# A change to a kernel

A Trainium2 kernel in raw Bass. Each change is traced through the code before it is run; then its result is given, and at the end why.

## The inputs

From the reference program:

~~~python
kernel_name = 'mk_adaln_d1_jaxref_r4_60af2d'
~~~

The reference program's inputs, by name, type and shape:

~~~text
L0_attn_x: float32 [4, 2048, 256]
L0_attn_Wq: float32 [256, 256]
L0_attn_Wk: float32 [256, 256]
L0_attn_Wv: float32 [256, 256]
L0_attn_Wo: float32 [256, 256]
L0_attn_bo: float32 [256]
L0_attn_proj: float32 [16, 64, 16]
L0_ffn_router_prob: float32 [4, 512, 4]
L0_ffn_norm_w: float32 [256]
L0_ffn_norm_b: float32 [256]
L0_ffn_q_w: float32 [256, 256]
L0_ffn_q_b: float32 [256]
L0_ffn_k_w: float32 [256, 256]
L0_ffn_k_b: float32 [256]
L0_ffn_v_w: float32 [256, 256]
L0_ffn_v_b: float32 [256]
L0_ffn_o_w: float32 [256, 256]
L0_ffn_o_b: float32 [256]
L0_c: float32 [4, 256]
L0_wmod: float32 [256, 1536]
~~~

## The kernel

This version passes the check below. Parts that the changes do not touch are left out, as marked.

~~~python
from contextlib import ExitStack
import concourse.bass as bass
from concourse import mybir
F32 = mybir.dt.float32
F32R = mybir.dt.float32r
ALU = mybir.AluOpType
ACT = mybir.ActivationFunctionType
AX = mybir.AxisListType
P = 128
# ... lines 10 to 15 stand in the diff
class Chain:
    def __init__(self, eng, sem):
        self.eng, self.sem, self.base, self.n, self.outer = eng, sem, 0, 0, []
    def __call__(self, ins):
        ins.then_inc(self.sem, 1)
        self.n += 1
        self.eng.wait_ge(self.sem, self.base + self.n)
    def enter(self, i, per):
        self.outer.append((self.base, self.n, per))
        self.base, self.n = self.base + self.n + i * per, 0
    def leave(self, trips):
        assert self.n == self.outer[-1][2], self.n
        self.base, n, per = self.outer.pop()
        self.n = n + per * trips
def adaln_block(nc, x, Wq, Wk, Wv, Wo, bo, proj, norm_w, norm_b, q_w, q_b, k_w, k_b, v_w, v_b, o_w, o_b,
                cond, wmod, out):
    B, T, D = x.shape
    NH, NM, DK = proj.shape
    H2N, EXPERTS = 8, 4
    DH = D // H2N
    KD = D // P
    NT, NC = T // P, T // CH
    GR = NH * NM // P
    assert NC == EXPERTS and NT == NC * TPC and KD == 2 and GR == 8
    PHI = 1.0 / NM ** 0.5
    QS = 1.0 / DK ** 0.5
# ... lines 42 to 44 left out
    slot_of = {e: s for s, e in enumerate(expert)}
# ... lines 46 to 53 left out
    STEPS = KT // 2
    MAXU = TPC * NC
    SLOTS = len(stages) * STEPS
# ... lines 57 to 68 left out
    k_scr = nc.dram_tensor("k_scr", (2, D, T), F32, kind="Internal").ap()
    q_scr = nc.dram_tensor("q_scr", (2, D, T), F32, kind="Internal").ap()
    one_scr = nc.dram_tensor("one_scr", (KS6, T), F32, kind="Internal").ap()
    with ExitStack() as ctx:
        def sb(name, shape, dt=F32, stack=ctx):
            return stack.enter_context(nc.sbuf_tensor(name, shape, dt))
        def sem(name):
            return ctx.enter_context(nc.semaphore(name))
        X = sb("X", [P, NT, D])
        W1T = sb("W1T", [P, 2, KD, 2 * D], F32R)
# ... lines 79 to 84 left out
        PB = sb("PB", [P, 2, 2, CH], F32R)
# ... lines 86 to 88 left out
        COLS = sb("COLS", [P, 4, KD])
        COLM = sb("COLM", [P, 2, 2])
        QBS = sb("QBS", [P, KD])
        ident = sb("ident", [P, P])
# ... lines 93 to 96 left out
        VE = sb("VE", [P, NT])
# ... lines 98 to 100 left out
        WN = sb("WN", [P, 8, KD, D], stack=s0)
        PN = sb("PN", [P, GR, P], stack=s0)
        WM = sb("WM", [P, KD, 6 * D], stack=s0)
        CT = sb("CT", [P, KD, B], stack=s0)
        CE = sb("CE", [P, KD, B], stack=s0)
        SC = sb("SC", [P, KD, B], stack=s0)
        SCB = sb("SCB", [P, KD, B, P], stack=s0)
        GS = sb("GS", [P, 2, 2, D], stack=s0)
        s0.close()
        s1 = ExitStack()
        QOP = sb("QOP", [97, QS6, CH], F32R, stack=s1)
        KOP = sb("KOP", [97, KS6, T], F32R, stack=s1)
        CS = sb("CS", [2 * DH, 2, CH], stack=s1)
        s1.close()
        PHIQ = sb("PHIQ", [P, GR, T])
        s2 = ExitStack()
        XH = sb("XH", [P, 2, D], stack=s2)
        HT = sb("HT", [P, KD, P], stack=s2)
        HTR = sb("HTR", [P, 2, KD, P], F32R, stack=s2)
        QK = sb("QK", [P, 2 * D], stack=s2)
        SQ = sb("SQ", [P, 2 * D], stack=s2)
        N2 = sb("N2", [P, 2, 2 * NH], stack=s2)
# ... lines 123 to 129 stand in the diff
        VE1, RSTD1 = sb("VE1", [P, 2], stack=s2), sb("RSTD1", [P, 2], stack=s2)
        s2.close()
        V2 = sb("V2", [P, KT, D])
        s4 = ExitStack()
        SUM = sb("SUM", [P, NC + 1, CH], stack=s4)
        s4.close()
        Hh = sb("Hh", [P, NT, D])
        s5 = ExitStack()
        PR = sb("PR", [P, 2, 2, 2, CH], stack=s5)
        TS0 = sb("TS0", [P, 2, 2, CH], stack=s5)
# ... lines 140 to 148 left out
        s3 = ExitStack()
        NUM = sb("NUM", [P, NC + 1, CH], stack=s3)
        s3.close()
        DENS = sb("DENS", [P, CH])
        KVS = DENS[:].rearrange("p (a j n) -> p a j n", a=2, j=2)
        NUMS = sb("NUMS", [P, 2, CH])
# ... lines 155 to 160 stand in the diff
        def out_ps(e):
            if e == 0:
                return bank(2, 2)
# ... lines 164 to 171 stand in the diff
                   one_set one_st k_one am am_rd mxt shift0 shift1 shift2 shift3 shift4 shift5
                   sc_b ex pv psum_t den2 cs_up c_out pool_own rcp at at_last base ops fin st0 st1 st2 st3 fin_n dve_own""".split()
        S = {n: sem(n) for n in names}
        q_in = [S[f"q_in{i}"] for i in range(QS6)]
        shift = [S[f"shift{i}"] for i in range(QS6)]
        block = ctx.enter_context(nc.Block())
# ... lines 178 to 181 left out
        def slot(s):
            return slice(s * TPC, (s + 1) * TPC)
# ... lines 184 to 201 left out
        def wait_all(eng, *waits):
            for s_, value in waits:
                eng.wait_ge(s_, value)
        @block.sync
        def _(sp):
            for w, src in enumerate((Wq, Wk, Wv, Wo, q_w, k_w, v_w, o_w)):
                sp.dma_start(WN[:, w], src.rearrange("(e p) d -> p e d", p=P)).then_inc(S["w_in"], 16)
            sp.dma_start(WM[:], wmod.rearrange("(k p) n -> p k n", p=P)).then_inc(S["c_in"], 16)
            for k in range(KD):
                sp.dma_start(CT[:, k], cond[:, k * P:(k + 1) * P].rearrange("b p -> p b"),
                             allow_slow_non_contiguous=True).then_inc(S["c_in"], 16)
            for dst, src in ((BO, bo), (VB, v_b), (OB, o_b)):
                sp.dma_start(dst[:], src.rearrange("(a n) -> a n", a=1).broadcast_to([P, D])).then_inc(S["vec_in"], 16)
            for n, src in enumerate((norm_w, norm_b, q_b, k_b)):
                sp.dma_start(COLS[:, n], src.rearrange("(k p) -> p k", p=P),
# ... lines 217 to 223 stand in the diff
                sp.dma_start(one_scr[i:i + 1, :].rearrange("o (p n) -> (o p) n", n=DH), ones[0:T // DH, :]
                             ).then_inc(S["one_st"], 16)
            sp.wait_ge(S["one_st"], 16 * KS6)
            def load_x(b, s):
                sp.dma_start(X[:, slot(s)], xv[:, bass.ds(b * NC + expert[s], 1)].rearrange("p o t d -> p (o t) d")
                             ).then_inc(S["x_first" if s == 0 else "x_rest"], 16)
            for s in range(NC):
                load_x(0, s)
            def load_q(b, u):
                h, c = units[u]
                for r, half in ((0, 0), (32, 1), (64, 0)):
                    sp.dma_start(QOP[r:r + DH, u % QS6].bitcast(F32),
                                 q_scr[half, h * DH:(h + 1) * DH, c * CH:(c + 1) * CH]).then_inc(q_in[u % QS6], 16)
            def batch(b, last):
                for s in range(NC):
                    e = expert[s]
                    for n, t in blocks(s):
                        dst, j = (k_scr, t) if t < 2 else (q_scr, t - 2)
                        sp.wait_ge(S["q_lo"], NQ * b + n + 1)
                        for half in range(2):
                            sp.dma_start(dst[half, j * P:(j + 1) * P, e * CH:(e + 1) * CH],
                                         QKS[:, n % 3, half].bitcast(F32)).then_inc(scr[n % 3], 16)
                    n0 = blocks(s)[0][0]
                    wait_all(sp, stored(b, n0), stored(b, n0 + 2))
                    for r, half in ((0, 0), (32, 0), (64, 1)):
                        sp.dma_start(KOP[r:r + DH, 0, e * CH:(e + 1) * CH].bitcast(F32),
                                     k_scr[half, 0:DH, e * CH:(e + 1) * CH]).then_inc(S[f"kf{e}"], 16)
# ... lines 251 to 253 left out
                def load_k(h):
                    for r, half in ((0, 0), (32, 0), (64, 1)):
                        sp.dma_start(KOP[r:r + DH, h % KS6].bitcast(F32),
                                     k_scr[half, h * DH:(h + 1) * DH, :]).then_inc(S[f"k_in{h}"], 16)
                def load_shift(u):
                    sp.wait_ge(S["mxt"], NU * b + u + 1)
                    for g in range(4):
                        dst = QOP[96:97, u % QS6, :].bitcast(F32).rearrange("o (t g n) -> o t g n", t=TPC, g=4)[:, :, g]
                        sp.dma_start(dst, MXT[32 * g:32 * g + TPC, u % 2, :]).then_inc(shift[u % QS6], 16)
# ... lines 263 to 281 left out
                for k, e in enumerate(results):
                    s = slot_of[e]
                    sp.wait_ge(S["fin"], NC * b + k + 1)
                    sp.dma_start(ov[:, bass.ds(b * NC + e, 1)].rearrange("p o t d -> p (o t) d"),
                                 X[:, slot(s)]).then_inc(st[s], 16)
# ... lines 287 to 297 left out
        def _(pool):
            g = nc.gpsimd
            g.memset(PN[:], 0.0).then_inc(S["nb0"], 1)
            g.memset(ident[:], 0.0).then_inc(S["id0"], 1)
            pool.wait_ge(S["id0"], 1)
            g.affine_select(out=ident[:], in_=ident[:], compare_op=ALU.not_equal, fill=1.0, base=0,
# ... lines 304 to 308 left out
            pool.wait_ge(S["setup_ok"], 1)
            def rsqrt_tile(b, t, par):
                wait_all(pool, (S["ve1"], b * NT + t + 1))
                g.tensor_tensor(RSTD1[:, par:par + 1], VE1[:, par:par + 1], minus_half[:, 0:1], ALU.pow
                                ).then_inc(S["rstd1"], 1)
            def low_h(b, t):
# ... lines 315 to 328 stand in the diff
                    wait_all(pool, (S[ready], n))
# ... lines 330 to 339 stand in the diff
                    src = X[:, bass.ds(t, 1)].rearrange("p t d -> p (t d)")
                    g.tensor_tensor(src, src, BOG[:], ALU.add).then_inc(S["xb"], 1)
                    if at < NT - 2:
                        low_h(b, t + 2)
                over_tiles(tile)
                for it in range(NC + 1):
                    if 1 <= it < NC:
                        s = it - 1
                        for op, m, ready, signal in ((ALU.mult, 2, "h2a", "h2m"), (ALU.add, 1, "h2m", "h2")):
                            wait_all(pool, (S[ready], (NC if ready == "h2a" else NC - 1) * b + s + 1))
                            g.tensor_tensor(Hh[:, slot(s)], Hh[:, slot(s)],
                                            MODB[:, bass.ds(b, 1), m, :].broadcast_to([P, TPC, D]), op
                                            ).then_inc(S[signal], 1)
# ... lines 353 to 359 left out
                gate = MODB[:, bass.ds(b, 1), 3, :]
                own_g(g.tensor_tensor(OWG[:], OWT[:], gate.broadcast_to([P, KD, D]), ALU.mult))
                for e in results:
                    s, m = slot_of[e], width[e]
                    own_g(g.tensor_tensor(Hh[:, slot(s), 0:m], Hh[:, slot(s), 0:m], OB[:, 0:m]
                                          .rearrange("p (o d) -> p o d", o=1).broadcast_to([P, TPC, m]), ALU.add))
                    own_g(g.tensor_tensor(Hh[:, slot(s)], Hh[:, slot(s)], gate.broadcast_to([P, TPC, D]), ALU.mult))
                    g.tensor_tensor(X[:, slot(s)], X[:, slot(s)], Hh[:, slot(s)], ALU.add).then_inc(S["base"], 1)
                own_g.leave(B)
                for k in range(SLOTS):
                    stage = stages[k // STEPS]
                    pool.wait_ge(S["ex"], exps(b, k // STEPS, k % STEPS, len(stage) - 1, 1))
                    if k >= PSUMS:
                        pool.wait_ge(S["den2"], SLOTS // 2 * b + (k - PSUMS) // 2 + 1)
                    pair = PR[:, k % 2, 0:len(stage)]
                    g.tensor_tensor(sums(k)[:, 0:len(stage)], pair[:, :, 0], pair[:, :, 1], ALU.add
                                    ).then_inc(S["psum_t"], 1)
                    for i, (z, at) in enumerate(RECIPROCALS):
                        if k == at + 1:
                            rows = min(width[z], P)
                            wait_all(pool, (S["rcp"], TPC * (len(RECIPROCALS) * b + i + 1)))
                            g.tensor_tensor(NUM[0:rows, z], NUM[0:rows, z], SUM[0:rows, z], ALU.mult
# ... lines 382 to 386 left out
        def _(act):
            a = nc.scalar
            act.wait_ge(S["c_in"], 16 * (1 + KD))
            a.activation(CE[:], CT[:], ACT.Exp, scale=-1.0).then_inc(S["sig"], 1)
            act.wait_ge(S["setup_ok"], 1)
            def modulated(b, t, at):
                n = b * NT + t
                waits = [(S["xT"], n + 1)]
                if at >= 1:
                    waits.append((S["qkv"], n))
                wait_all(act, *waits)
                for k in range(KD):
                    a.activation(HT[:, k], bank(5)[:, D + k * P:D + (k + 1) * P], ACT.Identity,
                                 bias=MODC[:, 0, k, bass.ds(b, 1)], scale=MODC[:, 1, k, bass.ds(b, 1)]
                                 ).then_inc(S["hT"], 1)
                    a.activation(HTR[:, 0, k], bank(5)[:, D + k * P:D + (k + 1) * P], ACT.Identity,
                                 bias=MODC[:, 0, k, bass.ds(b, 1)], scale=MODC[:, 1, k, bass.ds(b, 1)]
# ... lines 404 to 410 stand in the diff
            def squares(b, t, at):
# ... lines 412 to 418 stand in the diff
                if at >= 1:
                    act.wait_ge(S["xwq"], n)
# ... lines 421 to 426 stand in the diff
            def query_features(b, t, half):
                wait_all(act, (S["eqt"], 2 * (b * NT + t) + half + 1))
                a.activation(PHIQ[:, half * 4:half * 4 + 4, bass.ds(t * P, P)],
                             bank(6).rearrange("p (g n) -> p g n", g=4), ACT.Copy, bias=FAVOR_EPS * PHI,
                             scale=PHI).then_inc(S["phiq"], 1)
            def prelude(b):
# ... lines 433 to 438 left out
            def batch(b):
                def tile(t, par, at):
                    n = b * NT + t
                    if at >= 1:
                        query_features(b, t - 1, 0)
                    act.wait_ge(S["xk_sb"], n + 1)
                    a.activation(XSK[:], XSK[:], ACT.Exp).then_inc(S["expk"], 1)
                    if at < NT - 1:
                        project(b, t + 1, at + 1)
                    if at < NT - 1:
# ... lines 449 to 462 stand in the diff
                for it in range(NC + 3):
                    if it < NC:
                        g = b * NC + it
                        act.wait_ge(S["den"], g + 1)
                        if it > 0:
# ... lines 468 to 477 left out
                        for i2 in range(2):
                            half = slice(2 * i2, 2 * i2 + 2)
                            src = R[:, half].rearrange("p i j q (h o) -> p (i j q h) o", o=1)
                            a.activation(RB[:, half].rearrange("p i j (g d) -> p (i j g) d", d=DK),
                                         src.broadcast_to([P, 4 * 2 * 4, DK]), ACT.Copy).then_inc(S["rb"], 1)
                    if it >= 3:
                        for n, t in blocks(it - 3):
# ... lines 485 to 490 left out
                            if t >= 2:
                                kw = dict(bias=QBS[:, j:j + 1], scale=SCALE)
                            else:
                                kw = dict(bias=COLS[:, 3, j:j + 1])
                            a.activation(TMP[:, n % 2], bank(2 + n % 2), ACT.Identity, **kw).then_inc(S["q_tmp"], 1)
                            a.activation(QKS[:, n % 3, 0], bank(2 + n % 2), ACT.Identity, **kw).then_inc(S["q_hi"], 1)
                    if 2 <= it < NC + 2:
                        act.wait_ge(S["x2T"], b * NC + it - 1)
                        e = expert[it - 2]
                        for k in range(KD if e == 0 else 1):
                            weight, bias = ((COLM[:, e - 2, 0:1], COLM[:, e - 2, 1:2]) if e >= 2 else
                                            (COLS[:, 0, k:k + 1], COLS[:, 1, k:k + 1]))
                            a.activation(XNT[:, k], bank(k), ACT.Identity, bias=bias, scale=weight
                                         ).then_inc(S["xn_sb"], 1)
                def upper_rows(p):
                    rows = acc_rows(p)
                    act.wait_ge(S["pv"], SLOTS * b + STEPS * (p + 1))
                    if p >= 1:
                        act.wait_ge(S["fin_n"], len(stages) * b + p)
                    a.activation(CS[0:rows, 0], PS[2 * DH:2 * DH + rows, 6, :], ACT.Copy).then_inc(S["cs_up"], 1)
                    act.wait_ge(S["den2"], SLOTS // 2 * b + STEPS // 2 * (p + 1))
                    if p >= 1:
                        act.wait_ge(S["c_out"], len(stages) * b + p)
                    a.activation(CS[0:rows, 1], PS[2 * DH:2 * DH + rows, 7, :], ACT.Copy).then_inc(S["cs_up"], 1)
                for k in range(SLOTS):
                    p, n = k // STEPS, k % STEPS
                    if k >= 2:
                        act.wait_ge(S["pv"], SLOTS * b + k - 1)
                        act.wait_ge(S["psum_t"], SLOTS * b + k - 1)
                    for w in range(len(stages[p])):
                        for q in range(2):
                            act.wait_ge(S["sc_b"], exps(b, p, n, w, q))
                            a.activation(PR[:, k % 2, w, q], bank(score_bank(p, n, w, q)), ACT.Exp
# ... lines 524 to 530 left out
        def finish(dve, v, b, p, j):
            h, c = stages[p][0]
            z = NC if h >= 4 else c
            r, rows = h % 4 * DH, acc_rows(p)
            dve.wait_ge(S["cs_up"], 2 * (len(stages) * b + p) + j + 1)
            dst = (NUM, SUM)[j]
            v.tensor_tensor(dst[r:r + rows, z], PS[0:rows, 6 + j, :], CS[0:rows, j], ALU.add
                            ).then_inc(S[("fin_n", "c_out")[j]], 1)
        @block.vector
        def _(dve):
            v = nc.vector
            own = Chain(dve, S["dve_own"])
            dve.wait_ge(S["sig"], 1)
            own(v.tensor_scalar_add(CE[:], CE[:], 1.0))
            own(v.reciprocal(SC[:], CE[:]))
            own(v.tensor_tensor(SC[:], SC[:], CT[:], ALU.mult))
            for k in range(KD):
                for b in range(B):
                    v.tensor_copy(SCB[:, k, b], SC[:, k, b:b + 1].broadcast_to([P, P])).then_inc(S["sc_ok"], 1)
            dests = [(W1T, 0, QS), (W1T, 1, QS), (WvT, 0, 1.0), (WoT, 0, 1.0),
                     (W2T, 0, 1.0), (W2T, 1, 1.0), (W2T, 2, 1.0), (OWT, 0, 1.0)]
# ... lines 552 to 561 stand in the diff
            for j in range(2):
                dve.wait_ge(S["pT"], j + 1)
                own(v.tensor_copy(PB[:, 0, j], bank(j)))
                own(v.tensor_tensor(PB[:, 1, j], bank(j), PB[:, 0, j].bitcast(F32), ALU.subtract))
            dve.wait_ge(S["wT_sb"], 8)
            dve.wait_ge(S["vec_in"], 16 * 7)
            dve.wait_ge(S["mk0"], 1)
            for e in (2, 3):
                own(v.tensor_copy(COLM[0:width[e], e - 2], COLS[0:width[e], 0:2, 0]))
            own(v.tensor_scalar(QBS[:], COLS[:, 2], SCALE, None, ALU.mult))
            dve.wait_ge(S["mod"], 1)
            fm = bank(2)[:, 0:2 * KD * B].rearrange("p (m k b) -> p m k b", m=2, k=KD)
            own(v.tensor_copy(MODC[:, 0], fm[:, 0]))
            own(v.tensor_scalar(MODC[:, 1], fm[:, 1], 1.0, None, ALU.add))
            for b in range(B):
                dve.wait_ge(S["mod"], b + 2)
                own(v.tensor_copy(MODB[:, b].rearrange("p m d -> p (m d)"), bank(4 + b % 2 * 2, 2)))
                v.tensor_scalar(MODB[:, b, 2], MODB[:, b, 2], 1.0, None, ALU.add).then_inc(S["mod_sb"], 1)
                gate, t0, t1 = MODB[:, b, 0:4:3], GS[:, 0], GS[:, 1]
                own(v.tensor_scalar(t0, gate, 0.0, 2.0, ALU.is_ge, ALU.mult))
                own(v.tensor_scalar(t0, t0, -1.0, None, ALU.add))
                own(v.scalar_tensor_tensor(t1, gate, -1.0, gate, ALU.mult, ALU.max))
                own(v.scalar_tensor_tensor(gate, t1, FLOOR, t0, ALU.max, ALU.mult))
            dve.wait_ge(S["mod_sb"], B)
            v.tensor_copy(VE[:, 0:1], QBS[:, 0:1]).then_inc(S["setup_ok"], 1)
            dve.wait_ge(S["setup_ok"], 1)
            def statistics(tiles, srcs, signal):
                for t, src in zip(tiles, srcs):
                    v.bn_stats(STAT[:, t], src).then_inc(S["dve_own"], 1)
                    own.n += 1
                wait_all(dve, (S["dve_own"], own.base + own.n))
                for t in tiles:
                    v.bn_aggr(MV[:, t], STAT[:, t]).then_inc(S["dve_own"], 1)
                    own.n += 1
                dve.wait_ge(S["dve_own"], own.base + own.n)
                sl = slice(tiles[0], tiles[-1] + 1)
                v.tensor_scalar(VE[:, sl], MV[:, sl, 1], NORM_EPS, None, ALU.add).then_inc(S[signal], 1)
            def centred(dst, src, t):
# ... lines 600 to 657 stand in the diff
                dve.wait_ge(S["kvT"], b + 1)
                kvt = bank(6).rearrange("p (a g n) -> p a g n", a=2, g=GR)
                for half, r in ((0, slice(0, NM)), (1, slice(NM, P))):
                    cols = slice(half * DK, (half + 1) * DK)
                    v.tensor_copy(NW[r, :, cols], kvt[r, 0, :, cols]).then_inc(S["kw_ok"], 1)
                    for j in range(2):
                        c = 2 * j + half
                        v.tensor_copy(DW[r, 4 * j:4 * j + 4, c:c + 1], kvt[r, 1, 4 * j:4 * j + 4, 0:1]
                                      ).then_inc(S["kw_ok"], 1)
                own(v.memset(MXN[:], 0.0))
                def maxima(p0, p1):
                    for p in range(p0, min(p1, NU * MAXU)):
                        u, i, kc = stream[p]
                        dve.wait_ge(S["am"], NU * MAXU * b + p + 1)
                        v.tensor_reduce(MXP[:, u % 2, i, kc:kc + 1], bank(max_bank(p)), AX.X, ALU.max
                                        ).then_inc(S["am_rd"], 1)
                        if p == last_of[u]:
                            dve.wait_ge(S["am_rd"], NU * MAXU * b + p + 1)
                            own(v.tensor_reduce(MXN[:, u % 2, 0:TPC], MXP[:, u % 2], AX.X, ALU.max, negate=True))
# ... lines 677 to 680 left out
                for it in range(NC + 3):
                    g = b * NC + it
                    if it < NC:
# ... lines 684 to 686 left out
                        for j in range(2):
                            v_ins = v.tensor_scalar(R[:, :, j], bank(7).rearrange("p (i q n) -> p i q n", i=TPC, q=4)
                                                    [:, :, :, 2 * j:2 * j + 2], FAVOR_EPS, None, ALU.add)
                            own(v_ins)
                        v.reciprocal(R[:], R[:]).then_inc(S["rec"], 1)
                    if 1 <= it <= NC:
                        dve.wait_ge(S["rstd2"], g)
                        for i in range(TPC):
                            t = (it - 1) * TPC + i
                            v_ins = centred(Hh[:, t], X[:, t], t)
                            if i < TPC - 1:
                                own(v_ins)
                        v_ins.then_inc(S["h2a"], 1)
                    if it < NC:
                        if it > 0:
                            dve.wait_ge(S["yps"], 2 * g)
                        for i2 in range(2):
                            half = slice(i2 * 2 * P, (i2 + 1) * 2 * P)
# ... lines 705 to 716 left out
                    if it >= 3:
                        for n, t in blocks(it - 3):
                            dve.wait_ge(S["q_hi"], NQ * b + n + 1)
                            v.tensor_tensor(QKS[:, n % 3, 1], TMP[:, n % 2], QKS[:, n % 3, 0].bitcast(F32),
                                            ALU.subtract).then_inc(S["q_lo"], 1)
# ... lines 722 to 735 left out
                    if it < NC:
                        if it == 0:
                            dve.wait_ge(S["xb"], NT * (b + 1))
                        for i2 in range(2):
                            dve.wait_ge(S["yps"], 2 * g + i2 + 1)
                            half = slice(it * TPC + 2 * i2, it * TPC + 2 * i2 + 2)
                            v.tensor_tensor(X[:, half], bank(6 + i2).rearrange("p (t d) -> p t d", t=2), X[:, half],
                                            ALU.add).then_inc(S["x1"], 1)
                        dve.wait_ge(S["x1"], 2 * (g + 1))
                        statistics(range(it * TPC, (it + 1) * TPC), [X[:, it * TPC + i] for i in range(TPC)], "ve2")
# ... lines 746 to 750 left out
                dve.wait_ge(S["base"], NC * (b + 1))
                for k in range(SLOTS):
# ... lines 753 to 768 left out
                    for i, e in enumerate(results[:-1]):
# ... lines 770 to 774 left out
            def result(b, k):
                e = results[k]
                s, m = slot_of[e], width[e]
                src = out_ps(e).rearrange("p (t d) -> p t d", t=TPC)
                dve.wait_ge(S["ops"], b * NC + k + 1)
                dve.wait_ge(S["base"], b * NC + k + 1)
                v.tensor_tensor(X[:, slot(s), 0:m], src, X[:, slot(s), 0:m], ALU.add).then_inc(S["fin"], 1)
            def begin(b):
                dve.wait_ge(S["x_first"], 16 * (b + 1))
# ... lines 784 to 797 stand in the diff
                dve.wait_ge(S["fin_n"], len(stages) * (b + 1))
                for q in range(TPC):
                    own(divide_part(NC, q))
# ... lines 801 to 816 stand in the diff
                tail(b, b + 1 if b < B - 1 else None)
        @block.tensor
        def _(pe):
            mm, tr = nc.tensor.matmul, nc.tensor.transpose
            pe.wait_ge(S["id_ok"], 1)
            pe.wait_ge(S["w_in"], 16 * 8)
            for w in range(8):
                for k in range(KD):
                    for e in range(KD):
                        last = tr(bank(w)[:, k * D + e * P:k * D + (e + 1) * P], WN[:, w, e, k * P:(k + 1) * P], ident[:])
                last.then_inc(S["wT"], 1)
            pe.wait_ge(S["pj_in"], 16 * NH)
# ... lines 829 to 835 stand in the diff
            pe.wait_ge(S["wT_sb"], 3)
            for m in range(2):
                for e in range(KD):
                    o = (m * KD + e) * B
                    for k in range(KD):
                        last = mm(bank(2)[:, o:o + B], WM[:, k, m * D + e * P:m * D + (e + 1) * P], SC[:, k],
                                  start=k == 0, stop=k == KD - 1)
            last.then_inc(S["mod"], 1)
            for b in range(B):
                pe.wait_ge(S["wT_sb"], 8)
                if b >= 2:
                    pe.wait_ge(S["mod_sb"], b - 1)
                for q in range(2):
                    for k in range(KD):
                        last = mm(bank(4 + b % 2 * 2 + q), SCB[:, k, b], WM[:, k, (q + 1) * CH:(q + 2) * CH],
# ... lines 851 to 853 left out
            def x_transposes(b, t, par, at):
                n = b * NT + t
                pe.wait_ge(S["xh"], n + 1)
                if at >= 1:
                    pe.wait_ge(S["v_sb"], n)
                for k in range(KD):
                    last = tr(bank(5)[:, D + k * P:D + (k + 1) * P], XH[:, par, k * P:(k + 1) * P], ident[:])
                last.then_inc(S["xT"], 1)
            def project(b, t, at):
                n = b * NT + t
                pe.wait_ge(S["hT_lo"], n + 1)
                if at >= 1:
# ... lines 866 to 873 stand in the diff
                last.then_inc(S["qkv"], 1)
# ... lines 875 to 881 stand in the diff
            def query_features(b, t, half, at):
                n = b * NT + t
                if half == 0:
                    pe.wait_ge(S["expq"], n + 1)
                    if at >= 1:
                        pe.wait_ge(S["phiq"], 2 * n)
# ... lines 888 to 902 stand in the diff
                for a_ in range(2):
                    for j in range(2):
                        for q in range(4):
                            gr = 4 * j + q
                            W = V1[:, par, gr * 2 * DK:(gr + 1) * 2 * DK] if a_ == 0 else ones[:]
                            last = mm(bank(7)[32 * q:32 * q + 32, (2 * a_ + j) * P:(2 * a_ + j + 1) * P], W,
                                      PK[:, par, gr * P:(gr + 1) * P], start=at == 0 and a_ == 0 and j == 0,
                                      stop=at == NT - 1, skip_group_check=True, tile_position=(0, 32 * q))
                last.then_inc(S["kv"], 1)
            def batch(b, following):
# ... lines 913 to 928 stand in the diff
                over_tiles(tile)
                query_features(b, NT - 1, 0, NT - 1)
                query_features(b, NT - 1, 1, NT - 1)
                pe.wait_ge(S["kv_sb"], b + 1)
                pe.wait_ge(S["phiq"], 2 * NT * (b + 1))
                for a_ in range(2):
                    for j in range(2):
                        last = tr(bank(6)[:, (2 * a_ + j) * P:(2 * a_ + j + 1) * P], KVS[:, a_, j], ident[:])
                last.then_inc(S["kvT"], 1)
                pe.wait_ge(S["kw_ok"], 6 * (b + 1))
                pe.wait_ge(S["xq_sb"], NT * (b + 1))
                pe.wait_ge(S["v_sb"], NT * (b + 1))
                def maxima(p0, p1):
                    for p in range(p0, min(p1, NU * MAXU)):
# ... lines 943 to 955 left out
                        mm(bank(max_bank(p)), QOP[0:96, u % QS6, i * P:(i + 1) * P],
                           KOP[0:96, h % KS6, kc * CH:(kc + 1) * CH], start=True, stop=True
                           ).then_inc(S["am"], 1)
                for it in range(NC + 3):
                    g = b * NC + it
                    if it < NC:
                        cols = slice(it * CH, (it + 1) * CH)
                        if it > 0:
                            pe.wait_ge(S["x1"], 2 * g - 1)
                        for j in range(2):
                            for q in range(4):
                                last = mm(bank(6)[32 * q:32 * q + 32, :], DW[:, 4 * j + q], PHIQ[:, 4 * j + q, cols],
                                          start=j == 0, stop=j == 1, tile_position=(0, 32 * q))
                        last.then_inc(S["den"], 1)
                        for j in range(2):
                            if it > 0 and j == 0:
                                pe.wait_ge(S["mt"], 2 * g)
                            for q in range(4):
                                last = mm(bank(4 + j)[32 * q:32 * q + 32, :], NW[:, 4 * j + q],
                                          PHIQ[:, 4 * j + q, cols], start=True, stop=True,
                                          tile_position=(0, 32 * q))
# ... lines 977 to 1013 left out
                    if it < NC:
                        pe.wait_ge(S["gated"], 2 * (b + 1))
# ... lines 1016 to 1035 left out
                def output(k):
# ... lines 1037 to 1039 left out
                    rows = min(m, P)
# ... lines 1041 to 1060 left out
                def values(k):
# ... lines 1062 to 1070 left out
                    last.then_inc(S["pv"], 1)
                def denominators(m):
                    p, n = 2 * m // STEPS, 2 * m % STEPS
                    pe.wait_ge(S["psum_t"], SLOTS * b + 2 * m + 2)
# ... lines 1075 to 1142 left out
~~~

## The check

Each version is built for the chip and then run in the instruction-level simulator with its race detector on. The run must end, and the outputs must be finite and agree with the reference within bounds. A version can fail by a data race, a semaphore race, a deadlock, NaN or inf, wrong values, a read of memory that it has not written, or a refusal by the build. The simulator fills memory that was never written with NaN and refuses most reads of bytes that still belong to an earlier tile.

## Change 1, to the kernel above

~~~diff
--- before.py
+++ after.py
@@ -10,6 +10,7 @@
 CH = 512
 TPC = CH // P
 PARTS = ((0, 0), (0, 1), (1, 0))
+HP = P // 2
 FAVOR_EPS = 1e-6
 NORM_EPS = 1e-5
 FLOOR = 0.25
@@ -123,7 +124,6 @@
         QKT = sb("QKT", [P, 2, 4, P], F32R, stack=s2)
         MXK, MXQ = sb("MXK", [P, NH], stack=s2), sb("MXQ", [P, NH], stack=s2)
         XSK = sb("XSK", [P, NH * NM], stack=s2)
-        XSQ = sb("XSQ", [P, NH * NM], stack=s2)
         PK = sb("PK", [P, 2, NH * NM], stack=s2)
         V1 = sb("V1", [P, 2, D], stack=s2)
         STAT1, MV1 = sb("STAT1", [P, 2, 6], stack=s2), sb("MV1", [P, 2, 2], stack=s2)
@@ -155,6 +155,7 @@
         R = sb("R", [P, TPC, 2, 4, 2])
         RB = sb("RB", [P, TPC, 2, P])
         MT = sb("MT", [P, 2, CH])
+        XSQ = sb("XSQ", [P, 2, NH * NM])
         PS = ctx.enter_context(nc.psum_tensor("PS", [P, 8, CH], F32))
         def bank(i, n=1):
             return PS[:, i:i + n, :].rearrange("p b n -> p (b n)")
@@ -164,8 +165,8 @@
             return bank(0) if e == 1 else bank(1)[:, (0 if e == 2 else 4 * width[2]):][:, 0:TPC * width[e]]
         names = """w_in c_in vec_in pj_in id0 id_ok nb0 mh_ok mk0
                    wT wT_sb pT pT_sb sig sc_ok mod mod_sb setup_ok
-                   x_first x_rest ve1 rstd1 xh xT hT hT_hi hT_lo qkv qk_sb sq v_sb n2 qkT qkT_sb qkT_lo xwk xwq xk_sb xq_sb expk expq
-                   phik kv kv_sb eqt kvT phiq gated xb kw_ok
+                   x_first x_rest ve1 rstd1 xh xT hT hT_hi hT_lo qk qkv qk_sb sq v_sb n2 qkT qkT_sb qkT_lo xwk xwq xk_sb xq_sb expk expq
+                   phik kv n2_half kv_sb eqt kvT phiq gated xb kw_ok
                    den den_sb num num_sb denT rec rb rT mt yps x1
                    ve2 rstd2 ve3 rstd3 h2a h2m h2 x2 x2T xn_sb qp q_tmp q_hi q_lo scr0 scr1 scr2 vp v2_sb init_ok
                    q_in0 q_in1 q_in2 q_in3 q_in4 q_in5 kf0 kf1 kf2 kf3 k_in1 k_in2 k_in3 k_in4 k_in5 k_in6 k_in7
@@ -217,7 +218,7 @@
                              allow_slow_non_contiguous=True).then_inc(S["vec_in"], 16)
             sp.wait_ge(S["nb0"], 1)
             for h in range(NH):
-                r, c = h % 2 * NM, h % 8 * DK
+                r, c = h % 2 * NM, (h // 8 * 4 + h % 4) * DK
                 sp.dma_start(PN[r:r + NM, h // 2, c:c + DK], proj[h]).then_inc(S["pj_in"], 16)
             sp.wait_ge(S["one_set"], 1)
             for i in range(KS6):
@@ -315,14 +316,36 @@
                 n = b * NT + t
                 wait_all(pool, (S["hT"], KD * (n + 1)), (S["hT_hi"], KD * (n + 1)))
                 g.tensor_tensor(HTR[:, 1], HT[:], HTR[:, 0].bitcast(F32), ALU.subtract).then_inc(S["hT_lo"], 1)
+            def first_norm(b, t, par, at):
+                n = b * NT + t
+                if at >= 2:
+                    wait_all(pool, (S["xT"], n - 1))
+                if at == 0 and b > 0:
+                    wait_all(pool, (S["pv"], SLOTS * b))
+                wait_all(pool, (S["rstd1"], n + 1))
+                g.tensor_scalar(XH[:, par], X[:, t], MV1[:, par, 0:1], RSTD1[:, par:par + 1], ALU.subtract, ALU.mult
+                                ).then_inc(S["xh"], 1)
+            def norms(b, t, par):
+                wait_all(pool, (S["sq"], b * NT + t + 1))
+                sq = SQ[:].rearrange("p (h d) -> p h d", d=DK)
+                for i, w in enumerate((8, 4, 2)):
+                    g.tensor_tensor(sq[:, :, 0:w], sq[:, :, 0:w], sq[:, :, w:2 * w], ALU.add).then_inc(S["n2_half"], 1)
+                    pool.wait_ge(S["n2_half"], 3 * (b * NT + t) + i + 1)
+                order = dict(j=2, h=NH // 4)
+                even, odd = (sq[:, :, i].rearrange("p (j a h) -> p j a h", **order) for i in range(2))
+                g.tensor_tensor(N2[:, par].rearrange("p (a j h) -> p j a h", **order), even, odd, ALU.add
+                                ).then_inc(S["n2"], 1)
             def prelude(b):
                 rsqrt_tile(b, 0, 0)
+                first_norm(b, 0, 0, 0)
+                rsqrt_tile(b, 1, 1)
+                first_norm(b, 1, 1, 1)
+                rsqrt_tile(b, 2, 0)
                 gate = MODB[:, bass.ds(b, 1), 0, :]
                 g.tensor_tensor(WoG[:], WoT[:], gate.broadcast_to([P, KD, D]), ALU.mult).then_inc(S["gated"], 1)
                 g.tensor_tensor(BOG[:], BO[:], gate.rearrange("p o d -> p (o d)"), ALU.mult).then_inc(S["gated"], 1)
-                rsqrt_tile(b, 1, 1)
-                rsqrt_tile(b, 2, 0)
                 low_h(b, 0)
+                norms(b, 0, 0)
                 low_h(b, 1)
             def batch(b):
                 def rsqrt(cols, ready, signal, n):
@@ -330,10 +353,14 @@
                     g.tensor_tensor(RSTD[:, cols], VE[:, cols], minus_half[:, cols], ALU.pow).then_inc(S[signal], 1)
                 def tile(t, par, at):
                     n = b * NT + t
+                    if at < NT - 2:
+                        first_norm(b, t + 2, par, at + 2)
                     if at >= 2:
                         wait_all(pool, (S["kv"], n - 1))
                     wait_all(pool, (S["expk"], n + 1))
                     g.tensor_scalar(PK[:, par], XSK[:], FAVOR_EPS, PHI, ALU.add, ALU.mult).then_inc(S["phik"], 1)
+                    if at < NT - 1:
+                        norms(b, t + 1, 1 - par)
                     if at < NT - 3:
                         rsqrt_tile(b, t + 3, 1 - par)
                     wait_all(pool, (S["xh"], n + 1), (S["gated"], 2 * (b + 1)))
@@ -404,7 +431,7 @@
                                  ).then_inc(S["hT_hi"], 1)
             def project(b, t, at):
                 n = b * NT + t
-                act.wait_ge(S["qkv"], n + 1)
+                act.wait_ge(S["qk"], n + 1)
                 if at >= 1:
                     act.wait_ge(S["qkT"], n)
                 a.activation(QK[:], bank(4), ACT.Copy).then_inc(S["qk_sb"], 1)
@@ -412,7 +439,8 @@
                 n = b * NT + t
                 if at >= 1:
                     act.wait_ge(S["n2"], n)
-                a.activation(SQ[:], bank(4), ACT.Square).then_inc(S["sq"], 1)
+                act.wait_ge(S["qk_sb"], n + 1)
+                a.activation(SQ[:], QK[:], ACT.Square).then_inc(S["sq"], 1)
             def transposed(b, t, at):
                 n = b * NT + t
                 act.wait_ge(S["qkT"], n + 1)
@@ -421,6 +449,7 @@
                 a.activation(QKT[:, 0].rearrange("p a n -> p (a n)"), bank(4), ACT.Copy).then_inc(S["qkT_sb"], 1)
             def values_out(b, t, par, at):
                 n = b * NT + t
+                act.wait_ge(S["qkv"], n + 1)
                 if at >= 2:
                     act.wait_ge(S["kv"], n - 1)
                 a.activation(V1[:, par], bank(5)[:, 0:D], ACT.Copy).then_inc(S["v_sb"], 1)
@@ -449,14 +478,14 @@
                         squares(b, t + 1, at + 1)
                     if at < NT - 1:
                         values_out(b, t + 1, 1 - par, at + 1)
+                    if at < NT - 1:
+                        transposed(b, t + 1, at + 1)
                     if at >= 1:
                         query_features(b, t - 1, 1)
-                    if at < NT - 1:
-                        transposed(b, t + 1, at + 1)
                     if at < NT - 2:
                         modulated(b, t + 2, at + 2)
                     act.wait_ge(S["xq_sb"], n + 1)
-                    a.activation(XSQ[:], XSQ[:], ACT.Exp).then_inc(S["expq"], 1)
+                    a.activation(XSQ[:, par], XSQ[:, par], ACT.Exp).then_inc(S["expq"], 1)
                 over_tiles(tile)
                 query_features(b, NT - 1, 0)
                 query_features(b, NT - 1, 1)
@@ -552,10 +581,16 @@
             for w, (dst, o, s) in enumerate(dests):
                 dve.wait_ge(S["wT"], w + 1)
                 if w < 2:
-                    cols, src = slice(o * D, (o + 1) * D), bank(w).rearrange("p (k n) -> p k n", k=KD)
-                    own(v.tensor_scalar(dst[:, 0, :, cols], src, s, None, ALU.mult))
-                    v.scalar_tensor_tensor(dst[:, 1, :, cols], src, s, dst[:, 0, :, cols].bitcast(F32), ALU.mult,
-                                           ALU.subtract).then_inc(S["wT_sb"], 1)
+                    src = bank(w).rearrange("p (k n) -> p k n", k=KD)
+                    for k in range(KD):
+                        hi, lo = (dst[:, m_, k].rearrange("p (j x r d) -> p x j r d", j=2, x=2, r=2)[:, o]
+                                  for m_ in range(2))
+                        sk = src[:, k].rearrange("p (r j d) -> p j r d", r=2, j=2)
+                        for j in range(2):
+                            own(v.tensor_scalar(hi[:, j], sk[:, j], s, None, ALU.mult))
+                            own(v.scalar_tensor_tensor(lo[:, j], sk[:, j], s, hi[:, j].bitcast(F32), ALU.mult,
+                                                       ALU.subtract))
+                    v.tensor_copy(VE[:, 0:1], COLS[:, 0, 0:1]).then_inc(S["wT_sb"], 1)
                     continue
                 v.tensor_scalar(dst[:, :, o * D:(o + 1) * D], bank(w).rearrange("p (k n) -> p k n", k=KD), s, None,
                                 ALU.mult).then_inc(S["wT_sb"], 1)
@@ -600,58 +635,67 @@
                 return v.tensor_scalar(dst, src, MV[:, t, 0:1], RSTD[:, t:t + 1], ALU.subtract, ALU.mult)
             own(v.memset(NW[:], 0.0))
             own(v.memset(DW[:], 0.0))
-            def first_statistics(b, t, par):
-                v.bn_stats(STAT1[:, par], X[:, bass.ds(t, 1)].rearrange("p t d -> p (t d)")
-                           ).then_inc(S["dve_own"], 1)
+            def mark(ins):
+                ins.then_inc(S["dve_own"], 1)
                 own.n += 1
-                wait_all(dve, (S["dve_own"], own.base + own.n))
-                own(v.bn_aggr(MV1[:, par], STAT1[:, par]))
+                return own.base + own.n
+            def stats_of(b, t, par):
+                if t >= 2:
+                    dve.wait_ge(S["xh"], b * NT + t - 1)
+                return mark(v.bn_stats(STAT1[:, par], X[:, t]))
+            def aggregate(par, counted):
+                dve.wait_ge(S["dve_own"], counted)
+                return mark(v.bn_aggr(MV1[:, par], STAT1[:, par]))
+            def variance(par, counted):
+                dve.wait_ge(S["dve_own"], counted)
                 v.tensor_scalar(VE1[:, par:par + 1], MV1[:, par, 1:2], NORM_EPS, None, ALU.add
                                 ).then_inc(S["ve1"], 1)
-            def first_norm(b, t, par, at):
-                n = b * NT + t
-                wait_all(dve, (S["rstd1"], n + 1))
-                if at >= 2:
-                    dve.wait_ge(S["xT"], n - 1)
-                v.tensor_scalar(XH[:, par], X[:, bass.ds(t, 1)].rearrange("p t d -> p (t d)"), MV1[:, par, 0:1],
-                                RSTD1[:, par:par + 1], ALU.subtract, ALU.mult).then_inc(S["xh"], 1)
+            def first_statistics(b, t, par):
+                variance(par, aggregate(par, stats_of(b, t, par)))
             def low_qk(b, t):
                 n = b * NT + t
                 dve.wait_ge(S["qkT_sb"], n + 1)
                 v.tensor_tensor(QKT[:, 1].rearrange("p a n -> p (a n)"), bank(4),
                                 QKT[:, 0].bitcast(F32).rearrange("p a n -> p (a n)"), ALU.subtract
                                 ).then_inc(S["qkT_lo"], 1)
-            def norms(b, t, par):
-                dve.wait_ge(S["sq"], b * NT + t + 1)
-                v.tensor_reduce(N2[:, par], SQ[:].rearrange("p (h d) -> p h d", d=DK), AX.X, ALU.add
-                                ).then_inc(S["n2"], 1)
-            def shifted(b, n, at, src, mx, dst, n2, ready, read_by, read_count, signal, between=None):
+            def heads(ap):
+                return ap.rearrange("p (h m) -> p h m", m=NM)
+            def largest(src, mx, ready, n):
                 dve.wait_ge(ready, n + 1)
-                sc = src.rearrange("p (h m) -> p h m", m=NM)
-                own(v.tensor_reduce(mx[:], sc, AX.X, ALU.max))
+                return mark(v.tensor_reduce(mx[:], heads(src), AX.X, ALU.max))
+            def with_norm(mx, n2, n, counted):
                 dve.wait_ge(S["n2"], n + 1)
-                own(v.scalar_tensor_tensor(mx[:], n2, 0.5, mx[:], ALU.mult, ALU.add))
-                if between is not None:
-                    between()
-                if at >= 1:
-                    dve.wait_ge(read_by, read_count)
-                v.tensor_tensor(dst[:].rearrange("p (h m) -> p h m", m=NM), sc,
+                dve.wait_ge(S["dve_own"], counted)
+                return mark(v.scalar_tensor_tensor(mx[:], n2, 0.5, mx[:], ALU.mult, ALU.add))
+            def shifted(src, mx, dst, counted, signal):
+                dve.wait_ge(S["dve_own"], counted)
+                v.tensor_tensor(heads(dst), heads(src),
                                 mx[:].rearrange("p (h o) -> p h o", o=1).broadcast_to([P, NH, NM]),
                                 ALU.subtract).then_inc(signal, 1)
             def batch(b):
                 def tile(t, par, at):
                     n = b * NT + t
-                    shifted(b, n, at, bank(0, 2), MXK, XSK, N2[:, par, NH:], S["xwk"], S["phik"], n, S["xk_sb"])
-                    if at < NT - 2:
-                        first_norm(b, t + 2, par, at + 2)
+                    more = at < NT - 3
+                    k1 = largest(bank(0, 2), MXK, S["xwk"], n)
                     if at == 1:
                         dve.wait_ge(S["x_rest"], 16 * (NC - 1) * (b + 1))
-                    if at < NT - 3:
-                        first_statistics(b, t + 3, 1 - par)
-                    shifted(b, n, at, bank(2, 2), MXQ, XSQ, N2[:, par, :NH], S["xwq"], S["eqt"], 2 * n, S["xq_sb"],
-                            (lambda: low_qk(b, t + 1)) if at < NT - 1 else None)
+                    if more:
+                        s1 = stats_of(b, t + 3, 1 - par)
+                    k2 = with_norm(MXK, N2[:, par, NH:], n, k1)
+                    if at >= 1:
+                        dve.wait_ge(S["phik"], n)
+                    shifted(bank(0, 2), MXK, XSK[:], k2, S["xk_sb"])
+                    if more:
+                        s2 = aggregate(1 - par, s1)
+                    q1 = largest(bank(2, 2), MXQ, S["xwq"], n)
+                    if more:
+                        variance(1 - par, s2)
                     if at < NT - 1:
-                        norms(b, t + 1, 1 - par)
+                        low_qk(b, t + 1)
+                    q2 = with_norm(MXQ, N2[:, par, :NH], n, q1)
+                    if at >= 1:
+                        dve.wait_ge(S["eqt"], 2 * (n - 1))
+                    shifted(bank(2, 2), MXQ, XSQ[:, par], q2, S["xq_sb"])
                 over_tiles(tile)
                 dve.wait_ge(S["kv"], NT * (b + 1))
                 v.tensor_copy(DENS[:], bank(7)).then_inc(S["kv_sb"], 1)
@@ -784,14 +828,12 @@
                 first_statistics(b, 0, 0)
                 first_statistics(b, 1, 1)
             def begun(b):
-                norms(b, 0, 0)
                 low_qk(b, 0)
             def tail(b, following):
                 if following is not None:
                     begin(following)
                 finish(dve, v, b, len(stages) - 1, 0)
                 if following is not None:
-                    first_norm(following, 0, 0, 0)
                     first_statistics(following, 2, 0)
                 finish(dve, v, b, len(stages) - 1, 1)
                 dve.wait_ge(S["c_out"], len(stages) * (b + 1))
@@ -801,16 +843,12 @@
                     part = slice(q * P, (q + 1) * P)
                     v.tensor_tensor(NUM[:, NC, part], NUM[:, NC, part], SUM[:, NC, part], ALU.mult
                                     ).then_inc(S["at_last"], 1)
-                    if q == 1 and following is not None:
-                        first_norm(following, 1, 1, 1)
                 result(b, NC - 1)
                 wait_all(dve, (S["fin"], NC * (b + 1)))
                 if following is not None:
                     begun(following)
             begin(0)
-            first_norm(0, 0, 0, 0)
             first_statistics(0, 2, 0)
-            first_norm(0, 1, 1, 1)
             begun(0)
             for b in range(B):
                 batch(b)
@@ -829,7 +867,7 @@
             for j in range(2):
                 pe.wait_ge(S["wT_sb"], j + 1)
                 for q in range(4):
-                    last = tr(bank(j)[:, q * P:(q + 1) * P], PN[:, 4 * j + q], ident[:])
+                    last = tr(bank(j)[:, q * P:(q + 1) * P], PN[:, q // 2 * 4 + 2 * j + q % 2], ident[:])
                 last.then_inc(S["pT"], 1)
             pe.wait_ge(S["c_in"], 16 * (1 + KD))
             pe.wait_ge(S["sc_ok"], KD * B)
@@ -866,8 +904,9 @@
                     pe.wait_ge(S["qkT_lo"], n)
                 for m, (x_, w_) in enumerate(PARTS):
                     for k in range(KD):
-                        mm(bank(4), HTR[:, x_, k], W1T[:, w_, k], start=m == 0 and k == 0,
+                        last = mm(bank(4), HTR[:, x_, k], W1T[:, w_, k], start=m == 0 and k == 0,
                            stop=m == len(PARTS) - 1 and k == KD - 1)
+                last.then_inc(S["qk"], 1)
                 pe.wait_ge(S["hT"], KD * (n + 1))
                 for k in range(KD):
                     last = mm(bank(5)[:, 0:D], HT[:, k], WvT[:, k], start=k == 0, stop=k == KD - 1)
@@ -875,7 +914,6 @@
             def qk_transposes(b, t, at):
                 n = b * NT + t
                 pe.wait_ge(S["qk_sb"], n + 1)
-                pe.wait_ge(S["sq"], n + 1)
                 for q in range(4):
                     last = tr(bank(4)[:, q * P:(q + 1) * P], QK[:, q * P:(q + 1) * P], ident[:])
                 last.then_inc(S["qkT"], 1)
@@ -888,15 +926,18 @@
                 else:
                     pe.wait_ge(S["phiq"], 2 * n + 1)
                 for q in range(4):
-                    last = tr(bank(6)[:, q * P:(q + 1) * P], XSQ[:, (half * 4 + q) * P:(half * 4 + q + 1) * P], ident[:])
+                    last = tr(bank(6)[:, q * P:(q + 1) * P], XSQ[:, t % 2, (half * 4 + q) * P:(half * 4 + q + 1) * P], ident[:])
                 last.then_inc(S["eqt"], 1)
             def feature_scores(n, at, base, o, ready, free):
                 if at >= 1:
                     pe.wait_ge(S[free], n)
                 for j in range(2):
                     for m, (x_, w_) in enumerate(PARTS):
-                        last = mm(bank(base + j), QKT[:, x_, o + j], PB[:, w_, j], start=m == 0,
-                                  stop=m == len(PARTS) - 1)
+                        for r in range(2):
+                            rows = slice(HP * r, HP * r + HP)
+                            last = mm(bank(base + r)[:, 2 * P * j:2 * P * (j + 1)], QKT[rows, x_, 2 * j + o],
+                                      PB[rows, w_, j, 2 * P * r:2 * P * (r + 1)], start=m == 0,
+                                      stop=m == len(PARTS) - 1, tile_position=(HP * r, 0))
                 last.then_inc(S[ready], 1)
             def key_values(n, par, at):
                 pe.wait_ge(S["phik"], n + 1)
@@ -913,16 +954,15 @@
                 def tile(t, par, at):
                     n = b * NT + t
                     pe.wait_ge(S["qkT_lo"], n + 1)
-                    feature_scores(n, at, 0, 2, "xwk", "xk_sb")
+                    feature_scores(n, at, 0, 1, "xwk", "xk_sb")
+                    feature_scores(n, at, 2, 0, "xwq", "xq_sb")
                     if at >= 1:
                         query_features(b, t - 1, 0, at - 1)
                     if at < NT - 1:
                         project(b, t + 1, at + 1)
-                    feature_scores(n, at, 2, 0, "xwq", "xq_sb")
+                        qk_transposes(b, t + 1, at + 1)
                     if at >= 1:
                         query_features(b, t - 1, 1, at - 1)
-                    if at < NT - 1:
-                        qk_transposes(b, t + 1, at + 1)
                     if at < NT - 2:
                         x_transposes(b, t + 2, par, at + 2)
                     key_values(n, par, at)
~~~

### Trace

1. Hunks in order.
 - HP = 64 is added.
 - XSQ leaves the s2 stack, becomes [P, 2, 1024], and is declared after MT.
 - Semaphores qk and n2_half are added.
 - PN's column for head h changes.
 - Pool gains first_norm (XH) and norms (SQ, N2), called in prelude and tile.
 - ACT: project waits qk; squares reads QK instead of bank 4; values_out waits qkv; transposed moves up; the query Exp uses XSQ[:, par].
 - Vector setup: W1T is written in permuted columns, and a tensor_copy from COLS to VE carries wT_sb.
 - Vector tile: chains are interleaved through mark; first_norm and norms leave.
 - PE: PN transposes are reordered, qk is signalled, the sq wait is dropped, XSQ[:, t % 2] is read, and feature_scores runs in two row tiles.

2. Head layout: do the PN, W1T and PB permutations agree? GR = 8 and NH*NM = 1024, with PN group h // 2, give NH = 16, NM = 64, DK = 16. Column (h//8*4 + h%4)*16 puts heads 0-7 in columns 0-63 and 8-15 in 64-127. Transposes for j=0 take groups 0, 1, 4, 5 (heads 0-3, 8-11); j=1 takes 2, 3, 6, 7 (heads 4-7, 12-15). So PB[0:64, w, 0, 0:256] holds heads 0-3 and PB[64:128, w, 0, 256:512] holds heads 8-11. W1T column j*256 + o*128 + r*64 + d receives source column r*128 + j*64 + d, which is heads 8r+4j onward. After the 128-column transpose, QKT slot 2j+o holds those heads on partitions 64r. Scores go to bank base+r, columns 256j: heads 8r+4j to 8r+4j+3, natural order. The layout agrees, o=1 being keys.

3. Row tiles: can they collide in PSUM, or clear one another's sums? The Trainium skill's PSUM page says different row tiles must not write one bank together. r=0 writes bank base and r=1 writes base+1, so they differ. Its zero region is the whole bank, yet j=1 starts only after all three parts of j=0 have been issued in that bank, and matmuls write in program order. Closed.

4. norms: SQ has 32 heads of 16. Widths 8, 4, 2 then even + odd sum all 16, with n2_half waited on at 3n+1, 3n+2, 3n+3. Column order is (j, x, r, h) with h=4; a = (x, r) = 4, and the destination (a j h) is x*16 + 8r + 4j + h. Query norms land in :NH, key norms in NH:. All operands are SBUF, legal for GpSimd. For SQ reuse, ACT waits n2 >= n before rewriting it. Closed.

5. XSQ double buffer: at n=0 there is no wait; at n=2 the wait is eqt >= 2, both halves of tile 0, which used the same par; at the last tile it is 2(n-1). The space total cannot be formed. Whether t is a register inside over_tiles is not shown, so t % 2 and "if t >= 2" are left undecided.

6. bank 4 and QK: qk_transposes drops its wait on sq, and squares no longer reads bank 4 but QK, after qk_sb >= n+1. qk_sb also gates the transposes. The next QK write waits qkT >= n, for the transposes, and qk >= n+1, which follows hT_lo, which follows hT and hT_hi from ACT's modulated, issued after squares. values_out waits qkv >= n+1, so bank 5 is complete. Closed.

7. XH and MV1: Pool's first_norm waits rstd1 >= n+1, which follows ve1, which follows the awaited bn_aggr. Tile 2 waits xT >= n-1, the last reader of that XH slot. stats_of waits xh >= n-1 before rewriting STAT1 on the same par; aggregate follows it, so MV1 is not overwritten early. At start: Vector's statistics of tile 2 wait for xh = 1, and Pool produces it after rstd1 = 1 with no dependence on tile 2. No cycle appears. ACT's prelude is left out, so its order against norms(b, 0, 0) cannot be run by hand.

8. The W1T hunk's signal: "v.tensor_copy(VE[:, 0:1], COLS[:, 0, 0:1]).then_inc(S["wT_sb"], 1)". Who has written COLS by then? Sync does: "for n, src in enumerate((norm_w, norm_b, q_b, k_b))" starts DMAs into COLS[:, n] counted on vec_in. Are they awaited before w=0? Vector's earlier waits are sig >= 1, its own chain, and wT >= 1. sig comes from ACT after c_in >= 16*(1+KD) = 48, which covers WM and the two CT loads. wT comes from PE after id_ok and w_in >= 128, which cover ident and WN. "dve.wait_ge(S["vec_in"], 16 * 7)" stands after the whole dests loop and after wT_sb >= 8. The seven are BO, VB, OB and four COLS loads.

9. Could the queue itself order it? The COLS DMAs are issued after the w_in, c_in and BO/VB/OB loads on Sync, so completion of earlier loads says nothing of later ones. The Trainium skill's DMA page says that one queue does not order DMAs, and that only the full completion semaphore shows data landed. Pool's id_ok instruction lies among left-out lines; the printed part before it waits only id0, and nothing printed carries vec_in to Vector. So the read of COLS[:, 0, 0:1] at w=0, and again at w=1, is unordered with the DMA write of norm_w.

10. What would the run show? The copied value is harmless for VE, since statistics rewrites it later. By time, COLS may well have landed: Vector first needs the 48 of c_in, an Exp, several vector operations, eight weight transposes and eight awaited operations. So a read of unwritten bytes is possible but less likely than a race report. The old code's signal sat on the scalar_tensor_tensor and read only PSUM and W1T, so this read is new.

11. Weighing: permutations, norms, buffers and row tiles close. The COLS read holds on every schedule as two accesses ordered by nothing printed, and it occurs in setup, before any batch work. The forecast is a data race on COLS between Sync's DMA and Vector's copy; the lesser possibilities are a read of unwritten COLS and a refusal over dynamic t.

Verdict before the run: it fails with a data race (chance of passing: 8 in 100).

### Result

The version failed with a data race.

~~~text
RaceCondition: Single-core race (core 0)
READ(COLS) without proper synchronization with prior op WRITE(COLS) that updates vec_in to 64, but this READ only waited on vec_in >= 0. The prior op is SDMA packets on HWDGE queue of SP (qSPDynamicHW) engines 0,1,2,3,4,5,6,7,8,9,10,11,12,13,14,15 (#14 on engine 0).
Prior Instruction I-66 :  SP DMACopy out=[dt.float32@COLS_set:[[8, 128], [1, 2], [1, 1]]] in=[dt.float32@in_L0_ffn_norm_w_dram_set:[[1, 128], [128, 2], [1, 1]]] queue=qSPDynamicHW mode=Copy oob_is_err=True cce_op=AluOpType.bypass single_packet=False ant_dge_precooked=True  update:S[vec_in]+=16
Current Instruction I-8142 : DVE TensorCopy wait:S[dve_own]>=11 out=[dt.float32@VE_set:[[16, 128], [1, 1]]] in=[dt.float32@COLS_set:[[8, 128], [1, 1]]]  update:S[wT_sb]++1
~~~

## Trying a fix

Steps 8 and 9 found this fault: I-8142 is the copy reading COLS with vec_in >= 0, while I-66, the norm_w load, takes vec_in to 64. The repair carries wT_sb on the last scalar_tensor_tensor, so no copy or later wait is needed.

~~~diff
--- before.py
+++ after.py
@@ -589,7 +589,10 @@
                         for j in range(2):
                             own(v.tensor_scalar(hi[:, j], sk[:, j], s, None, ALU.mult))
-                            own(v.scalar_tensor_tensor(lo[:, j], sk[:, j], s, hi[:, j].bitcast(F32), ALU.mult,
-                                                       ALU.subtract))
-                    v.tensor_copy(VE[:, 0:1], COLS[:, 0, 0:1]).then_inc(S["wT_sb"], 1)
+                            v_ins = v.scalar_tensor_tensor(lo[:, j], sk[:, j], s, hi[:, j].bitcast(F32), ALU.mult,
+                                                           ALU.subtract)
+                            if k == KD - 1 and j == 1:
+                                v_ins.then_inc(S["wT_sb"], 1)
+                            else:
+                                own(v_ins)
                     continue
                 v.tensor_scalar(dst[:, :, o * D:(o + 1) * D], bank(w).rearrange("p (k n) -> p k n", k=KD), s, None,
~~~

Both early reads of COLS vanish. Every earlier W1T operation is awaited through own before the final one, whose completion gives one wT_sb for each of w=0 and w=1, as the transposes expect. Own counts only operations it receives, so its values stay exact. The remaining risk is a second fault hidden behind this setup race, chiefly in left-out prelude order or reused s2 memory; the printed waits for XH, N2, XSQ and bank 4 close. Chance of passing: 77 in 100.

The patched version passed the check.

The pass confirms that the last `v_ins` can carry wT_sb. It cures the fault by removing both reads of COLS, adds no wait and keeps the whole layout change; it was not run on a chip. In the forecast's "Every earlier W1T operation is awaited through own", one detail is loose: w=0's final operation signals wT_sb and is outside own's count. The printed transposes for j=0 wait on that signal.

## Why change 1 failed

The rule is the checker's: a read must be ordered after the write it meets. Before the change wT_sb rode on the scalar_tensor_tensor, which reads only PSUM and W1T, so COLS was first read after `dve.wait_ge(S["vec_in"], 16 * 7)`.

On a chip the read is equally unordered, but the value is dead: `v.tensor_copy(VE[:, 0:1], QBS[:, 0:1])` overwrites VE later in setup and no printed line reads it before.

The trace in hindsight. The forecast was right. Step 8 decided it, by listing Vector's waits before w = 0 and finding vec_in after the loop; step 9 closed the escape through queue order.

Step 10 is false in "eight weight transposes": wT >= 1 needs KD*KD = 4, for w = 0. Its view that a race report was likelier than unwritten bytes held.

Step 5 left dynamic `t` undecided, and steps 7 and 9 met left-out lines (ACT's prelude, Pool's id_ok). The patched version keeps the `t` expressions and the new prelude order, so those doubts close for build and simulator; the message settles id_ok, as no vec_in wait reached Vector.

To carry over. When a change hangs a semaphore signal on a new filler instruction, check that the filler's own source has been awaited at that point, even if its result is never used.
